# A change to a kernel

A Trainium2 kernel in raw Bass. Each change is traced through the code before it is run; then its result is given, and at the end why.

## The inputs

From the reference program:

~~~python
kernel_name = 'mk_seq_postln_d2_jaxref_r4_19a700'
~~~

The reference program's inputs, by name, type and shape:

~~~text
L0_attn_x: float32 [4, 2048, 256]
L0_attn_Wqkvg: float32 [1024, 256]
L0_attn_bqkvg: float32 [1024]
L0_attn_wave_frequency: float32 [16]
L0_attn_wave_damping: float32 [16]
L0_attn_wave_phase: float32 [16]
L0_attn_field_coupling: float32 [16, 16]
L0_attn_Wout: float32 [256, 256]
L0_attn_bout: float32 [256]
L0_ffn_sim_matrix: float32 [256, 16]
L0_ffn_gates: float32 [16]
L0_ffn_q_proj: float32 [16, 256, 64]
L0_ffn_k_proj: float32 [16, 256, 64]
L0_ffn_v_proj: float32 [16, 256, 64]
L0_ffn_o_proj: float32 [16, 64, 256]
L1_attn_W_in: float32 [256, 1024]
L1_attn_conv_w: float32 [512, 1, 4]
L1_attn_conv_b: float32 [512]
L1_attn_W_x: float32 [512, 32]
L1_attn_W_dt: float32 [512, 512]
L1_attn_b_dt: float32 [512]
L1_attn_A_log: float32 [16]
L1_attn_D: float32 [512]
L1_attn_W_out: float32 [512, 256]
L1_ffn_router_indices: int32 [512, 2]
L1_ffn_routing_weights: float32 [512, 8]
L1_ffn_gate_up_proj: float32 [8, 256, 512]
L1_ffn_gate_up_proj_bias: float32 [8, 512]
L1_ffn_down_proj: float32 [8, 256, 256]
L1_ffn_down_proj_bias: float32 [8, 256]
~~~

## The kernel

This version passes the check below. Parts that the changes do not touch are left out, as marked.

~~~python
import math
from contextlib import ExitStack
import concourse.bass as bass
from concourse import mybir
F32 = mybir.dt.float32
F32R = mybir.dt.float32r
BF16 = mybir.dt.bfloat16
I32 = mybir.dt.int32
ALU = mybir.AluOpType
ACT = mybir.ActivationFunctionType
AX = mybir.AxisListType
P = 128
BATCH, SEQ, D = 4, 2048, 256
TILES = SEQ // P
CHUNK = 512
CHUNKS = SEQ // CHUNK
KC = D // P
# ... lines 18 to 20 left out
EXPERTS, EHD = 16, 64
# ... lines 22 to 24 left out
MOE_E, MOE_TOK, MOE_F = 8, 512, 256
LIMIT, ALPHA = 7.0, 1.702
MASKED = -1e30
HALF = SEQ // 2
def build_program(nc, t, out):
    kpad = nc.dram_tensor("kernel_rows", (HEADS, 640), F32).ap()
    x2_dram = nc.dram_tensor("x_after_layer0", (BATCH, SEQ, D), F32).ap()
    x2T_dram = nc.dram_tensor("xT_after_layer0", (BATCH, D, SEQ), F32).ap()
    bc_dram = nc.dram_tensor("bc_rows", (2 * STATE, SEQ), F32).ap()
    top = ExitStack()
    with top:
        copies = {}
        def tile(stack, name, shape, dt=F32):
            copies[name] = copies.get(name, 0) + 1
            named = name if copies[name] == 1 else f"{name}_{copies[name]}"
            return stack.enter_context(nc.sbuf_tensor(named, shape, dt))
        sems = {}
        def sem(name):
            if name not in sems:
                sems[name] = nc.alloc_semaphore(name=name)
            return sems[name]
# ... lines 46 to 52 left out
        PS = top.enter_context(nc.psum_tensor("PS", [P, 8 * CHUNK], F32))
        def bank(i, n=1):
            return PS[:, i * CHUNK:(i + n) * CHUNK]
        ident = tile(top, "ident", [P, P])
        ones = tile(top, "ones", [P, P])
        eps_pow = tile(top, "eps_pow", [P, TILES])
        half_pow = tile(top, "half_pow", [P, TILES])
        def layer_norm(name, s, tok, xT=None, tiles=TILES, tr_bank=6, times=1):
# ... lines 61 to 67 left out
            class Steps:
# ... lines 69 to 71 left out
                def statistics(dve, g):
# ... lines 73 to 79 left out
                    if times == 2:
                        dve.tensor_scalar(var[:, 4 * g:4 * g + 4], mv[:, 4 * g:4 * g + 4, 1], 1.0 + EPS, EPS * EPS,
                                          ALU.mult, ALU.add).then_inc(var_ready, 1)
# ... lines 83 to 91 left out
                def scale(dve, g, to=None):
                    dve.wait_ge(rstd_ready, g + 1)
                    for i in range(4 * g, 4 * g + 4):
                        last = dve.tensor_scalar((tok if to is None else to)[:, i, :], tok[:, i, :], mv[:, i, 0:1], rstd[:, i:i + 1],
                                                 ALU.subtract, ALU.mult)
                    last.then_inc(norm_done, 1)
                @staticmethod
                def transpose(pe, g):
                    pe.wait_ge(norm_done, g + 1)
                    for p in (2 * g, 2 * g + 1):
                        if p >= 2:
                            pe.wait_ge(tr_copied, p - 1)
                        for k in range(KC):
                            for j in range(2):
                                o = bank(tr_bank + p % 2)[:, k * 256 + j * P:k * 256 + (j + 1) * P]
                                last = pe.transpose(o, tok[:, 2 * p + j, k * P:(k + 1) * P], ident[:, :])
                        last.then_inc(tr_ready, 1)
# ... lines 109 to 119 left out
            def _(pool):
                pool.memset(ident[:, :], 0.0)
                pool.memset(ones[:, :], 1.0)
                pool.memset(eps_pow[:, :], -0.5)
                pool.memset(half_pow[:, :], 0.5).then_inc(c0, 1)
                pool.wait_ge(c0, 1)
                pool.affine_select(out=ident[:, :], in_=ident[:, :], compare_op=ALU.not_equal, fill=1.0,
                                   base=0, pattern=[[-1, P]], channel_multiplier=1).then_inc(c1, 1)
        layer0(nc, t, out, top, tile, sem, sems, clear, release, bank, ident, ones, half_pow, layer_norm, kpad, x2_dram,
               x2T_dram)
        layer1(nc, t, out, top, tile, sem, sems, clear, bank, ident, ones, layer_norm, x2_dram, x2T_dram,
               bc_dram)
def layer0(nc, t, out, top, tile, sem, sems, clear, release, bank, ident, ones, half_pow, layer_norm, kpad, x2_dram,
           x2T_dram):
    with ExitStack() as L:
        wqkvg = tile(L, "wqkvg", [P, KC, 4 * D])
        wout = tile(L, "wout", [P, KC, D])
        wmoh = [tile(L, "wmoh_" + part, [P, KC, EXPERTS * QKV], F32R) for part in ("hi", "lo")]
        wo = [tile(L, "wo_" + part, [P, EXPERTS * EHD // P, D], F32R) for part in ("hi", "lo")]
        bq = tile(L, "bq", [P, 4 * KC])
        bg_half = tile(L, "bg_half", [P, KC])
# ... lines 141 to 147 stand in the diff
        xT = tile(L, "xT", [P, KC, SEQ])
        with ExitStack() as s:
            freq, damp, phase = (tile(s, n, [HEADS, 1]) for n in ("freq", "damp", "phase"))
            ti = tile(s, "ti", [HEADS, FIELD], I32)
            tf = tile(s, "tf", [HEADS, FIELD])
            ang = tile(s, "ang", [HEADS, FIELD])
# ... lines 154 to 160 left out
            sim = tile(s, "sim", [P, KC, EXPERTS])
            simsq = tile(s, "simsq", [P, KC, EXPERTS])
            simr = tile(s, "simr", [P, EXPERTS])
            gts = tile(s, "gts", [P, EXPERTS])
            wmoh_in = tile(s, "wmoh_in", [P, KC, EXPERTS * QKV])
            wo_in = tile(s, "wo_in", [P, EXPERTS * EHD // P, D])
# ... lines 167 to 171 left out
            with nc.Block() as block:
# ... lines 173 to 186 left out
                    sp.dma_start(kpad, krow[:, :]).then_inc(kst, 16)
                    sp.wait_ge(kst, 16)
                    sp.dma_start(toep[:, :, :], bass.AP(tensor=kpad.tensor, offset=0,
                                                        ap=[[1, P], [640, HEADS], [1, FIELD]])).then_inc(tl, 16)
                    sp.wait_ge(tl, 16)
                    sp.wait_ge(big, 16 * 6)
# ... lines 193 to 199 stand in the diff
                    pool.affine_select(out=causal[:, :], in_=causal[:, :], compare_op=ALU.is_ge, fill=MASKED,
                                       base=0, pattern=[[-1, P]], channel_multiplier=1).then_inc(c_mask, 1)
                    pool.wait_ge(v1, 7)
                    pool.tensor_tensor(simr[:, :], simr[:, :], half_pow[:, 0:EXPERTS], ALU.pow).then_inc(pw, 1)
                @block.scalar
                def _(act):
# ... lines 206 to 210 left out
                    act.activation(sm[:, 1:2], sm[:, 0:1], ACT.Exp, scale=-1.0).then_inc(a1, 1)
# ... lines 212 to 214 left out
                    act.activation(decay[:, :], tf[:, :], ACT.Exp, scale=sm[:, 3:4]).then_inc(a1, 1)
                    act.wait_ge(v1, 3)
                    act.activation(fc[:, :], fc[:, :], ACT.Exp, accum_out=sm[:, 6:7]).then_inc(a1, 1)
# ... lines 218 to 223 left out
                def _(dve):
# ... lines 225 to 231 left out
                    dve.tensor_scalar(sm[:, 3:4], sm[:, 3:4], -1.0, None, ALU.mult).then_inc(v1, 1)
                    dve.reduce_max(sm[:, 4:5], fc[:, :], axis=AX.X)
# ... lines 234 to 240 left out
                    dve.tensor_scalar(ang[:, :], tf[:, :], freq[:, :], phase[:, :], ALU.mult, ALU.add)
                    dve.drain()
                    dve.tensor_scalar(turns[:, :], ang[:, :], 1 / two_pi, 0.25, ALU.mult, ALU.add)
# ... lines 244 to 247 left out
                    for part in (hi, mid, lo):
                        dve.drain()
                        dve.scalar_tensor_tensor(ang[:, :], turns[:, :], -part, ang[:, :], ALU.mult, ALU.add)
# ... lines 251 to 257 left out
                    dve.tensor_scalar(fc[:, :], fc[:, :], sm[:, 6:7], 0.5, ALU.mult, ALU.mult)
                    dve.drain()
                    dve.tensor_copy(fcx[:, :, :], fc[:, :].unsqueeze(2).broadcast_to([HEADS, HEADS, HD]))\
                       .then_inc(v1, 1)
                    dve.wait_ge(a1, 6)
                    dve.tensor_tensor(decay[:, :], decay[:, :], ang[:, :], ALU.mult)
                    dve.drain()
                    dve.tensor_reduce(sm[:, 7:8], decay[:, :], AX.X, ALU.add, apply_absolute_value=True)
# ... lines 266 to 271 left out
                    dve.tensor_scalar(krow[:, P - 1:P - 1 + FIELD], decay[:, :], sm[:, 7:8], None, ALU.mult)\
                       .then_inc(v1, 1)
                    dve.tensor_tensor(simsq[:, :, :], sim[:, :, :], sim[:, :, :], ALU.mult)
                    dve.tensor_scalar(gate_sig[:, :], gate_sig[:, :], 0.5, 0.5, ALU.mult, ALU.add)
                    dve.tensor_reduce(dm[:, :], ident[:, :].rearrange("p (j d) -> p d j", d=HD), AX.X, ALU.add)\
                       .then_inc(sq_ready, 1)
                    dve.wait_ge(m1, 1)
                    dve.tensor_copy(simr[:, :], bank(0)[:, 0:EXPERTS]).then_inc(v1, 1)
# ... lines 280 to 284 left out
                    for k in range(KC):
                        dve.tensor_tensor(simn[:, k, 0:EXPERTS], sim[:, k, :], simr[:, :], ALU.mult)
                    dve.wait_ge(m1, 2)
                    for k in range(KC):
                        dve.tensor_tensor(cct[:, k, :].rearrange("p (i d) -> p i d", d=HD),
                                          bank(1 + k)[:, 0:HEADS].unsqueeze(2).broadcast_to([P, HEADS, HD]),
                                          dm[:, :].unsqueeze(1).broadcast_to([P, HEADS, HD]), ALU.mult)
# ... lines 292 to 296 left out
                def _(pe):
                    pe.wait_ge(sq_ready, 1)
                    for k in range(KC):
                        last = pe.matmul(bank(0)[:, 0:EXPERTS], ones[:, :], simsq[:, k, :],
                                         start=(k == 0), stop=(k == KC - 1))
                    last.then_inc(m1, 1)
                    fr = fcx[:, :, :].rearrange("i j d -> i (j d)")
                    for k in range(KC):
                        last = pe.matmul(bank(1 + k)[:, 0:HEADS], fr[:, k * P:(k + 1) * P],
                                         ident[0:HEADS, 0:HEADS], start=True, stop=True)
                    last.then_inc(m1, 1)
        outside = set(sems)
        tok = tile(L, "tok", [P, TILES, D])
        ss, rs = tile(L, "ss", [P, TILES]), tile(L, "rs", [P, TILES])
        with nc.Fori(0, BATCH) as b:
            with ExitStack() as s:
                wave_branch(nc, t, b, s, tile, sem, bank, ident, tok, xT, wqkvg, bq, bg_half, bout, wout, toep,
                            cct, layer_norm, simn, half_pow, ss, rs)
            with ExitStack() as s:
                head_mixture(nc, t, b, s, tile, sem, bank, ident, half_pow, tok, xT, wmoh, wo, simn, gate_sig, causal,
# ... lines 317 to 320 left out
def wave_branch(nc, t, b, s, tile, sem, bank, ident, tok, xT, wqkvg, bq, bg_half, bout, wout, toep, cct,
# ... lines 322 to 328 left out
    first = s.enter_context(ExitStack())
# ... lines 330 to 334 left out
    with nc.Block() as block:
        @block.sync
        def _(sp):
            sp.dma_start(tok[:, :, :], t["x"][b].rearrange("(i p) d -> p i d", p=P)).then_inc(sem("tok_in"), 16)
            sp.wait_ge(sem("tok_in"), 16)
        @block.gpsimd
        def _(pool):
            pool.memset(dpad[:, :, :, :], 0.0)
            pool.wait_ge(sem("tok_in"), 16)
            pool.tensor_tensor(tok[:, :, :], tok[:, :, :], bout[:, :].unsqueeze(1).broadcast_to([P, TILES, D]),
                               ALU.add)
        @block.tensor
        def _(pe):
            for u, (c, n) in enumerate(units):
                if u >= 2:
                    pe.wait_ge(used, u - 1)
                for kind in range(4):
                    m = kind * KC + c
                    for k in range(KC):
                        last = pe.matmul(bank(4 * (u % 2) + kind), wqkvg[:, k, m * P:(m + 1) * P],
                                         xT[:, k, n * CHUNK:(n + 1) * CHUNK], start=(k == 0), stop=(k == KC - 1))
                last.then_inc(proj, 1)
        @block.scalar
        def _(act):
            for u, (c, n) in enumerate(units):
                act.wait_ge(proj, u + 1)
                if u >= 2:
                    act.wait_ge(used, u - 1)
                w = u % 2
                q, k, g = bank(4 * w), bank(4 * w + 1), bank(4 * w + 3)
                act.activation(tmp[:, w, 0, :], q, ACT.Exp, bias=bq[:, c:c + 1])
                act.activation(tmp[:, w, 1, :], q, ACT.Relu, bias=bq[:, c:c + 1])
                act.activation(tmp[:, w, 2, :], k, ACT.Exp, bias=bq[:, KC + c:KC + c + 1])
                act.activation(tmp[:, w, 3, :], k, ACT.Relu, bias=bq[:, KC + c:KC + c + 1])
                act.activation(tmp[:, w, 4, :], g, ACT.Tanh, bias=bg_half[:, c:c + 1], scale=0.5)\
                   .then_inc(feat, 1)
        @block.vector
        def _(dve):
# ... lines 373 to 377 left out
            for u, (c, n) in enumerate(units):
# ... lines 379 to 384 left out
                dve.scalar_tensor_tensor(qg[:, c, at], tmp[:, w, 4, :], 1.0, qf[:, 0, :], ALU.add, ALU.mult)
                deposit = dep[:, c, :] if n == 0 else dep_late[:, w, :]
                dve.scalar_tensor_tensor(deposit, bank(4 * w + 2), bq[:, 2 * KC + c:2 * KC + c + 1],
                                         qf[:, 1, :], ALU.add, ALU.mult).then_inc(used, 1)
                dve.drain()
                dve.tensor_reduce(tail[:, c, n:n + 1], deposit[:, LAST if n == 0 else 0:CHUNK], AX.X, ALU.add)
# ... lines 391 to 393 left out
                if n == CHUNKS - 1:
                    dve.drain()
                    dve.tensor_reduce(dep[:, c, LAST:LAST + 1], tail[:, c, :], AX.X, ALU.add)
                    dve.drain()
                    reverse(c, FIELD // P - 1)
    tr, trc, cv, cvc, fcr = (sem(n) for n in ("dep_tr", "dep_copied", "conv_ready", "conv_copied", "field_ready"))
    wd, mm, su = sem("wave_done"), sem("wout_ready"), sem("wout_used")
    sr, sp_, lr = (sem(n) for n in ("norm_sums", "norm_root", "logits_mm"))
    first.close()
    sq = tile(s, "sq", [P, 2, D])
    ln1 = layer_norm("ln1", s, tok, xT)
    with nc.Block() as block:
        @block.tensor
        def _(pe):
            def logits(g):
                pe.wait_ge(ln1.copied, 2 * g + 2)
                for i in range(4 * g, 4 * g + 4):
                    for k in range(KC):
                        last = pe.matmul(bank(5)[:, i * EXPERTS:(i + 1) * EXPERTS], xT[:, k, i * P:(i + 1) * P],
                                         simn[:, k, 0:EXPERTS], start=(k == 0), stop=(k == KC - 1))
                last.then_inc(lr, 1)
            for sc in range(4):
                for c in range(KC):
                    last = pe.transpose(bank(sc)[:, c * P:(c + 1) * P], conv[:, c, sc * P:(sc + 1) * P], ident[:, :])
                last.then_inc(tr, 1)
# ... lines 419 to 449 left out
        def _(act):
            for c in range(KC):
                act.wait_ge(cv, c + 1)
                act.activation(conv[:, c, :], bank(4 + c), ACT.Copy).then_inc(cvc, 1)
            for g in range(TILES // 4):
                act.wait_ge(ln1.done, g + 1)
                for i in range(4 * g, 4 * g + 4):
                    if i >= 2:
                        act.wait_ge(sr, i - 1)
                    act.activation(sq[:, i % 2, :], tok[:, i, :], ACT.Square, accum_out=ss[:, i:i + 1])\
                       .then_inc(sr, 1)
                ln1.copy(act, g)
        @block.gpsimd
        def _(pool):
            def norm(g):
                w = slice(4 * g, 4 * g + 4)
                pool.wait_ge(sr, 4 * g + 4)
                pool.tensor_tensor(rs[:, w], ss[:, w], half_pow[:, w], ALU.pow).then_inc(sp_, 1)
            for g in range(TILES // 4):
                ln1.root(pool, g)
                if g >= 2:
                    norm(g - 2)
            norm(TILES // 4 - 2)
            norm(TILES // 4 - 1)
        @block.vector
        def _(dve):
            for sc in range(4):
                dve.wait_ge(tr, sc + 1)
# ... lines 478 to 481 left out
            for m in range(KC):
                dve.wait_ge(fcr, m + 1)
                dve.tensor_copy(lastg[:, m:m + 1], bank(6 + m)[:, LAST:LAST + 1])
                dve.tensor_tensor(qg[:, m, 0:LAST + 1], qg[:, m, 0:LAST + 1], bank(6 + m)[:, 0:LAST + 1], ALU.mult)
            dve.drain()
            for n in range(CHUNKS):
                at = slice(max(LAST + 1, n * CHUNK), (n + 1) * CHUNK)
                for m in range(KC):
                    op = dve.tensor_scalar(qg[:, m, at], qg[:, m, at], lastg[:, m:m + 1], None, ALU.mult)
# ... lines 491 to 494 left out
                    dve.tensor_tensor(tok[:, i, :], tok[:, i, :], bank(i % 5)[:, 0:D], ALU.add).then_inc(su, 1)
                ln1.statistics(dve, g)
                if g:
                    ln1.scale(dve, g - 1)
            ln1.scale(dve, TILES // 4 - 1)
def head_mixture(nc, t, b, s, tile, sem, bank, ident, half_pow, tok, xT, wmoh, wo, simn, gate_sig, causal, ident_bf,
# ... lines 501 to 506 stand in the diff
    k_lo = tile(heads, "k_lo", [P, SEQ], F32R)
    v = tile(heads, "v", [P, TILES, P])
    with ExitStack() as g:
        lg, ex, fb, rep = (tile(g, n, [P, TILES, EXPERTS]) for n in ("lg", "ex", "fb", "rep"))
        top8 = tile(g, "top8", [P, TILES, 8])
        best = tile(g, "best", [P, TILES])
# ... lines 513 to 516 left out
        qk = tile(g, "qk", [P, 2, 2, 2, EHD])
        kz = sem("k_lo_zeroed")
        xhi, xlo = (tile(g, n, [P, 2, KC, P], F32R) for n in ("xhi", "xlo"))
        SLABS = EXPERTS * QKV // CHUNK
# ... lines 521 to 527 left out
        with nc.Block() as block:
            @block.gpsimd
            def _(pool):
                pool.memset(v[:, :, EHD:P], 0.0)
                for i in range(TILES):
                    pool.wait_ge(hi, i + 1)
                    if i >= 2:
                        pool.wait_ge(pr, SLABS * (i - 1))
                    pool.tensor_tensor(xlo[:, i % 2, :, :], xT[:, :, i * P:(i + 1) * P],
                                       xhi[:, i % 2, :, :].bitcast(F32), ALU.subtract).then_inc(lo, 1)
                    if i == 1:
                        pool.memset(k_lo[:, :].bitcast(F32), 0.0).then_inc(kz, 1)
            @block.tensor
            def _(pe):
# ... lines 542 to 549 left out
                def logits(g):
                    for i in range(4 * g, 4 * g + 4):
                        at = (i - TILES // 2) * EXPERTS
                        for k in range(KC):
                            last = pe.matmul(bank(7)[:, at:at + EXPERTS], xT[:, k, i * P:(i + 1) * P],
                                             simn[:, k, 0:EXPERTS], start=(k == 0), stop=(k == KC - 1))
# ... lines 556 to 580 left out
            def _(dve):
                def low_parts(i):
# ... lines 583 to 586 left out
                    dve.tensor_tensor(q_parts[EHD:P, at], bank(6 + i % 2)[EHD:P, 0:P], q_parts[EHD:P, at].bitcast(F32),
                                      ALU.subtract)
                    dve.tensor_tensor(k_lo[0:EHD, at], bank(6 + i % 2)[0:EHD, P:2 * P], k_hi2[0:EHD, at].bitcast(F32),
                                      ALU.subtract).then_inc(ql, 1)
                def wide(a):
                    return a.unsqueeze(2).broadcast_to([P, TILES // 2, EXPERTS])
                def gating(half):
                    w = slice(half * TILES // 2, (half + 1) * TILES // 2)
                    dve.wait_ge(sp_, 2 * half + 2)
                    dve.tensor_scalar(rs[:, w], rs[:, w], 1e-12, None, ALU.max)
                    dve.drain()
                    dve.reciprocal(rs[:, w], rs[:, w])
                    dve.drain()
                    dve.wait_ge(lr, 2 * half + 2)
                    dve.tensor_tensor(lg[:, w, :], bank(5 + 2 * half)[:, 0:TILES // 2 * EXPERTS].rearrange("p (i e) -> p i e", e=EXPERTS),
                                      wide(rs[:, w]), ALU.mult).then_inc(lt, 1)
                    dve.drain()
                    dve.tensor_tensor(lg[:, w, :], lg[:, w, :],
                                      gate_sig[:, :].unsqueeze(1).broadcast_to([P, TILES // 2, EXPERTS]), ALU.subtract)\
# ... lines 606 to 620 left out
                    dve.tensor_tensor(fb[:, w, :], fb[:, w, :], wide(best[:, w]), ALU.mult)
                    dve.wait_ge(lx, half + 1)
                    dve.scalar_tensor_tensor(ex[:, w, :], lg[:, w, :], 0.0, ex[:, w, :], ALU.is_gt, ALU.mult)
# ... lines 624 to 626 left out
                    dve.tensor_reduce(ss[:, w], ex[:, w, :], AX.X, ALU.add)
                    dve.drain()
                    dve.reciprocal(ss[:, w], ss[:, w])
                    dve.drain()
                    dve.tensor_tensor(rw[:, w, :], ex[:, w, :], wide(ss[:, w]), ALU.mult).then_inc(gd, 1)
                gating(0)
                for i in range(TILES):
                    if i == 1:
                        gating(1)
                    for e in range(4, EXPERTS):
# ... lines 637 to 642 left out
                        op = dve.scalar_tensor_tensor(acc[:, i % 2, e % 4, :], expert(e), rw[:, i, e:e + 1],
                                                      acc[:, i % 2, e % 4, :], ALU.mult, ALU.add)
# ... lines 645 to 652 left out
                    dve.tensor_tensor(v[:, i, 0:EHD], acc2[:, 0, 2 * EHD:QKV], acc2[:, 1, 2 * EHD:QKV], ALU.add)
                    twice = [acc2[:, j, 0:2 * EHD].rearrange("p (w d) -> p w d", d=EHD).unsqueeze(2)
                             .broadcast_to([P, 2, 2, EHD]) for j in range(2)]
# ... lines 656 to 661 left out
            def _(act):
# ... lines 663 to 666 left out
                def weigh(i):
# ... lines 668 to 671 left out
                    for e in range(4):
                        if e in (0, 2):
                            act.wait_ge(pr, SLABS * i + expert_slab(e) + 1)
                        act.activation(acc[:, i % 2, e, :], expert(e), ACT.Copy, scale=rw[:, i, e:e + 1]).then_inc(pa, 1)
# ... lines 676 to 680 left out
                def exp_logits(half):
                    w = slice(half * TILES // 2, (half + 1) * TILES // 2)
                    act.wait_ge(le, half + 1)
                    act.activation(ex[:, w, :], lg[:, w, :], ACT.Exp).then_inc(lx, 1)
# ... lines 685 to 687 left out
                for i in range(TILES):
                    weigh(i)
                    if i + 2 < TILES:
                        round_x(i + 2)
                    if i == 0:
                        exp_logits(1)
                    if i:
# ... lines 695 to 704 stand in the diff
            "attn_used"))
        chunks = [(i, c, min(CHUNK, (i + 1) * P - c * CHUNK)) for i in range(TILES)
                  for c in range(-(-(i + 1) * P // CHUNK))]
        first = {i: min(n for n, x in enumerate(chunks) if x[0] == i) for i in range(TILES)}
        first[TILES] = len(chunks)
        with nc.Block() as block:
            @block.sync
            def _(sp):
# ... lines 713 to 718 stand in the diff
                    engine.wait_ge(tc_first, i + 1)
                else:
                    engine.wait_ge(tc, n - i)
            @block.tensor
            def _(pe):
                def scores(i):
                    tile_q = slice(i * P, (i + 1) * P)
                    for n in range(first[i], first[i + 1]):
                        _, c, keys = chunks[n]
                        if i and c < first[i] - first[i - 1]:
                            pe.wait_ge(pr, first[i - 1] + c + 1)
                        at = slice(c * CHUNK, c * CHUNK + keys)
                        pe.matmul(bank(c)[:, 0:keys], q_parts[:, tile_q], k_hi2[:, at], start=True, stop=False)
                        diagonal = n == first[i + 1] - 1
                        last = pe.matmul(bank(c)[:, 0:keys], q_parts[:, tile_q], k_lo[:, at], start=False,
                                         stop=not diagonal)
                        if diagonal:
                            last = pe.matmul(bank(c)[:, keys - P:keys], ident_bf[:, :], causal[:, :], start=False,
                                             stop=True)
                        last.then_inc(sr, 1)
                def values(n):
                    i, c, keys = chunks[n]
                    copied(pe, n)
                    if c == 0 and i >= 2:
                        pe.wait_ge(ou, i - 1)
                    for j in range(keys // P):
# ... lines 745 to 749 left out
                for i in range(TILES):
                    if i + 1 < TILES:
                        scores(i + 1)
                    for n in range(first[i], first[i + 1]):
                        _, c, keys = chunks[n]
                        pe.wait_ge(pr, n + 1)
                        if n >= 2:
# ... lines 757 to 763 stand in the diff
                            values(n - 1)
                values(len(chunks) - 1)
            @block.vector
            def _(dve):
                def maximum(i):
# ... lines 769 to 780 stand in the diff
                    dve.wait_ge(pr, first[i + 1])
                    dve.reduce_sum(dsum[:, i:i + 1], den[:, i, 0:first[i + 1] - first[i]], axis=AX.X)
                    dve.drain()
                    dve.reciprocal(dsum[:, i:i + 1], dsum[:, i:i + 1])
                    dve.drain()
                    dve.wait_ge(pv, first[i + 1])
                    dve.tensor_scalar(attn[:, i, :], bank(6 + i % 2)[:, 0:EHD], dsum[:, i:i + 1], None, ALU.mult)\
                       .then_inc(ou, 1)
                maximum(0)
                for i in range(TILES):
# ... lines 791 to 794 left out
                    for n in range(first[i] + 1, first[i + 1]):
                        keys = chunks[n][2]
                        dve.wait_ge(tr, n + 1)
                        if n >= 2:
                            dve.wait_ge(pv, n - 1)
                        dve.tensor_copy(probT[:, n % 2, 0:keys], bank(4 + n % 2)[:, 0:keys]).then_inc(tc, 1)
                result(TILES - 1)
            @block.scalar
            def _(act):
                for i in range(TILES):
# ... lines 805 to 811 stand in the diff
                    act.wait_ge(tr, n + 1)
                    if n >= 2:
                        act.wait_ge(pv, n - 1)
                    act.activation(probT[:, n % 2, 0:keys], bank(4 + n % 2)[:, 0:keys], ACT.Copy).then_inc(tc_first, 1)
# ... lines 816 to 825 stand in the diff
            @block.sync
            def _(sp):
                for g in range(TILES // 4):
                    rows = slice(4 * g * P, 4 * (g + 1) * P)
                    sp.wait_ge(ln2.done, g + 1)
                    sp.dma_start(x2_dram[b][rows, :].rearrange("(i p) d -> p i d", p=P),
                                 tok[:, 4 * g:4 * g + 4, :]).then_inc(st, 16)
                    sp.wait_ge(ln2.copied, 2 * g + 2)
                    sp.dma_start(x2T_dram[b].rearrange("(k p) n -> p k n", p=P)[:, :, rows],
                                 x2T[:, :, rows]).then_inc(st, 16)
                sp.wait_ge(st, 2 * 16 * TILES // 4)
            @block.gpsimd
            def _(pool):
# ... lines 839 to 848 stand in the diff
            @block.tensor
            def _(pe):
                def project(i):
                    pe.wait_ge(tc, 2 * i + 2)
                    if i >= 2:
                        pe.wait_ge(yu, i - 1)
                    for q, (x, part, k) in enumerate(passes):
                        last = pe.matmul(bank(4 + i % 2)[:, 0:D], x[:, i % 2, k, :], wo[part][:, k, :],
# ... lines 857 to 863 stand in the diff
                    for h in range(2):
                        for k in range(4 * h, 4 * h + 4):
                            last = pe.transpose(bank(2 * (i % 2) + h)[:, (k % 4) * P:(k % 4 + 1) * P],
                                                flat[:, k * P:(k + 1) * P], ident[:, :])
                        last.then_inc(tr, 1)
                    if i:
                        project(i - 1)
                    if i >= 9 and i % 4 == 1:
                        ln2.transpose(pe, (i - 9) // 4)
                project(TILES - 1)
                ln2.transpose(pe, 2)
                ln2.transpose(pe, 3)
            @block.vector
            def _(dve):
                def add(i):
                    dve.wait_ge(yr, i + 1)
                    dve.tensor_tensor(tok[:, i, :], tok[:, i, :], bank(4 + i % 2)[:, 0:D], ALU.add).then_inc(yu, 1)
                def low_parts(i):
                    for h in range(2):
                        dve.wait_ge(th, 2 * i + h + 1)
                        if i >= 2:
                            dve.wait_ge(yr, i - 1)
# ... lines 886 to 902 left out
            def _(act):
                for i in range(TILES):
                    for h in range(2):
                        act.wait_ge(tr, 2 * i + h + 1)
                        if i >= 2:
                            act.wait_ge(yr, i - 1)
                        act.activation(mix_hi[:, i % 2, 4 * h:4 * h + 4, :],
                                       bank(2 * (i % 2) + h).rearrange("p (k n) -> p k n", k=4),
                                       ACT.Copy).then_inc(th, 1)
                    if i >= 9 and i % 4 == 1:
                        ln2.copy(act, (i - 9) // 4)
                ln2.copy(act, 2)
                ln2.copy(act, 3)
def layer1(nc, t, out, top, tile, sem, sems, clear, bank, ident, ones, layer_norm, x2_dram, x2T_dram, bc_dram):
    with ExitStack() as L:
        kept = tile(L, "kept", [P, MOE_TOK // P, D])
        with ExitStack() as W:
# ... lines 920 to 928 left out
            xT = tile(W, "x2T", [P, KC, SEQ])
# ... lines 930 to 932 left out
            with nc.Block() as block:
                @block.sync
                def _(sp):
                    for dst, w in ((w_x_in, t["W_in"][:, 0:INNER]), (w_z, t["W_in"][:, INNER:2 * INNER]),
                                   (w_dt, t["W_dt"]), (w_x, t["W_x"])):
                        sp.dma_start(dst[:, :, :], w.rearrange("(k p) n -> p k n", p=P)).then_inc(ld, 16)
                    with nc.allow_non_contiguous_dma(reason="vectors, once"):
                        sp.dma_start(cw[:, :, :], t["conv_w"].rearrange("(m p) j -> p m j", p=P)).then_inc(ld, 16)
                        for dst, name in ((cb, "conv_b"), (bdt, "b_dt"), (dskip, "D")):
                            sp.dma_start(dst[:, :], t[name].rearrange("(m p) -> p m", p=P)).then_inc(ld, 16)
                    sp.dma_start(a_neg[:, :], t["A_log"].partition_broadcast(P)).then_inc(ld, 16)
                    for half in range(2):
                        at = slice(half * HALF, (half + 1) * HALF)
                        sp.dma_start(xT[:, :, at], x2T_dram[BATCH - 1].rearrange("(k p) n -> p k n", p=P)[:, :, at])\
                          .then_inc(first_xT[half], 16)
                @block.scalar
                def _(act):
                    act.wait_ge(ld, 16 * 9)
                    act.activation(a_neg[:, :], a_neg[:, :], ACT.Exp).then_inc(av, 1)
                    act.mul(cw[:, :, :], cw[:, :, :], 0.5)
                    act.mul(cb[:, :], cb[:, :], 0.5)
                    act.mul(w_x[:, :, STATE:2 * STATE], w_x[:, :, STATE:2 * STATE], 0.5)
                @block.vector
                def _(dve):
                    dve.wait_ge(av, 1)
                    dve.tensor_scalar(a_neg[:, :], a_neg[:, :], -1.0, None, ALU.mult)
                    for m in range(KI):
                        dve.tensor_scalar(skip[:, m, :], ident[:, :], dskip[:, m:m + 1], 0.5, ALU.mult, ALU.mult)
            with ExitStack() as s:
                u = tile(s, "u", [P, KI, SEQ])
                dt = tile(s, "dt", [P, KI, SEQ])
                dtu = tile(s, "dtu", [P, KI, SEQ])
# ... lines 965 to 987 left out
                        def _(sp):
                            J.sync(sp)
                            J.stored(sp)
                        @block.gpsimd
                        def _(pool):
                            J.gpsimd(pool)
                        @block.tensor
                        def _(pe):
                            J.tensor(pe)
                        @block.scalar
                        def _(act):
                            J.scalar(act)
                        @block.vector
                        def _(dve):
                            J.vector(dve)
# ... lines 1003 to 1010 left out
                            def _(sp):
                                S.sync(sp)
                                O.sync(sp)
                                J.sync(sp)
                                J.stored(sp)
                            @block.gpsimd
                            def _(pool):
                                S.gpsimd(pool)
                                J.gpsimd(pool)
                                O.gpsimd(pool)
                            @block.tensor
                            def _(pe):
                                S.tensor(pe, O)
                                O.tensor(pe)
                                J.tensor(pe)
                            @block.scalar
                            def _(act):
                                S.scalar(act, O)
                                O.scalar(act)
                                J.scalar(act)
                            @block.vector
                            def _(dve):
                                S.vector(dve)
                                O.vector(dve)
                                J.vector(dve)
# ... lines 1036 to 1041 left out
                        def _(sp):
                            S.sync(sp)
                            O.sync(sp)
                            O.stored(sp)
                        @block.gpsimd
                        def _(pool):
                            S.gpsimd(pool)
                            O.gpsimd(pool)
                        @block.tensor
                        def _(pe):
                            S.tensor(pe, O)
                            O.tensor(pe)
                        @block.scalar
                        def _(act):
                            S.scalar(act, O)
                            O.scalar(act)
                        @block.vector
                        def _(dve):
                            S.vector(dve)
                            O.vector(dve)
                            O.last_scale(dve)
# ... lines 1063 to 1066 left out
def projection(nc, tile, sem, bank, ident, xT, w_x_in, w_dt, w_x, cw, cb, bdt, a_neg, bc_dram, u, dt, dtu, b_cols,
# ... lines 1068 to 1073 left out
    th = hc[:, :, :, :].rearrange("p a m n -> p a (m n)")
    pr, cp, cv, tr, uu, z = (sem(n) for n in (
# ... lines 1076 to 1083 left out
    class Steps:
# ... lines 1085 to 1187 left out
        def scalar(act):
# ... lines 1189 to 1201 left out
            def tanh(v):
                act.wait_ge(cv, v + 1)
                act.activation(th[:, v % 2, :], xc[:, v % 3, :], ACT.Tanh).then_inc(tr, 1)
# ... lines 1205 to 1216 left out
            def exp_ln(v):
# ... lines 1218 to 1220 left out
                act.activation(x, x, ACT.Exp).then_inc(ln, 1)
# ... lines 1222 to 1264 left out
        def vector(dve):
# ... lines 1266 to 1274 left out
            def silu(v):
                half, m = units[v]
                dve.wait_ge(tr, v + 1)
                dve.scalar_tensor_tensor(u[:, m, half * HALF:(half + 1) * HALF], th[:, v % 2, :], 1.0,
                                         xc[:, v % 3, :], ALU.add, ALU.mult).then_inc(uu, 1)
# ... lines 1280 to 1284 left out
            def softplus(v):
# ... lines 1286 to 1291 left out
                dve.tensor_tensor(dtu[:, m, at], dt[:, m, at], u[:, m, at], ALU.mult).then_inc(dd, 1)
# ... lines 1293 to 1311 left out
def selective_scan(nc, sem, bank, ident, tok, u, dt, dtu, b_cols, turned0, skip, a_neg, bc_dram, kept, da, h, hc, c_sb,
# ... lines 1313 to 1327 left out
    xt, xd, pd, br, dr, sd, sv, hr, yr, yd = (sem(n) for n in (
# ... lines 1329 to 1335 left out
    class Steps:
# ... lines 1337 to 1339 left out
        def tensor(pe, after):
# ... lines 1341 to 1369 left out
            def gather(s_, j):
# ... lines 1371 to 1385 left out
                op.then_inc(yr, 1)
# ... lines 1387 to 1409 left out
        def scalar(act, after):
# ... lines 1411 to 1423 left out
            def decay(s_):
# ... lines 1425 to 1427 left out
                act.activation(da[:, s_ % 2, :, :], dt[:, :, span(q)], ACT.Exp, scale=a_neg[:, n:n + 1]).then_inc(dr, 1)
# ... lines 1429 to 1433 left out
            def keep_y(q):
                act.wait_ge(yr, 2 * N * (q + 1))
# ... lines 1436 to 1453 left out
        def gpsimd(pool):
            for s_ in range(S):
# ... lines 1456 to 1459 left out
                for j in range(2):
                    p = 2 * s_ + j
                    pool.wait_ge(sd, KI * s_ + 2 * j + 2)
                    if p >= 3:
                        pool.wait_ge(yr, p - 2)
# ... lines 1465 to 1468 left out
        def vector(dve):
            for s_, (q, n) in enumerate(steps):
                for m in range(KI):
# ... lines 1472 to 1478 left out
                    first = state[:, n, m:m + 1] if q else 0.0
                    dve.tensor_tensor_scan(h[:, s_ % 2, m, :], da[:, s_ % 2, m, :],
                                           fill_bank(("b", s_, m)), first, ALU.mult, ALU.add).then_inc(sd, 1)
    return Steps
def output(nc, b, ahead, g, tile, sem, bank, ident, tok, xT, w_z, w_x_in, w_out, w_in_dram, w_out_dram, dt, dtu, turned0,
# ... lines 1484 to 1486 left out
    th = dtu[:, :, (CHUNKS - 1) * CHUNK:CHUNKS * CHUNK].rearrange("p (w j) n -> p w j n", w=2)
    xT_in = [sem(f"next_x2T{half}") for half in range(2)]
    pr, tr, yt, zu, mm, su, st = (sem(n) for n in ("z_proj", "z_tanh", "y_turned", "z_used", "out_mm",
                                                       "out_used", "out_stored"))
    loaded = [sem(f"tok2_in{n}") for n in range(CHUNKS)]
# ... lines 1492 to 1497 left out
    class Steps:
# ... lines 1499 to 1550 left out
        def z_tanh(act, u):
# ... lines 1552 to 1554 left out
            act.activation(th[:, u % 2, :, :], bank(Z + 2 * (u % 2), 2).rearrange("p (j n) -> p j n", j=2),
                           ACT.Tanh, scale=0.5).then_inc(tr, 1)
# ... lines 1557 to 1563 left out
        def vector(dve):
            def gate(u):
                n, h = units[u]
                at = slice(n * CHUNK, (n + 1) * CHUNK)
                dve.wait_ge(tr, u + 1)
# ... lines 1569 to 1573 left out
                dve.tensor_tensor(dt[:, 2 * h:2 * h + 2, at], th[:, u % 2, :, :],
                                  bank(YB, 2).rearrange("p (j n) -> p j n", j=2), ALU.mult).then_inc(zu, 1)
# ... lines 1576 to 1598 left out
        def sync(sp):
# ... lines 1600 to 1613 left out
            for g in range(TILES // 4):
                sp.wait_ge(ln34.done, g + 1)
                sp.dma_start(out[b][4 * g * P:4 * (g + 1) * P, :].rearrange("(i p) d -> p i d", p=P),
                             tok[:, 4 * g:4 * g + 4, :]).then_inc(st, 16)
        @staticmethod
        def stored(sp):
            sp.wait_ge(st, 16 * TILES // 4)
    return Steps
def experts(nc, t, out, s, tile, sem, bank, ident, ones, tok, layer_norm):
    MT = MOE_TOK // P
    GU = 2 * MOE_F
    st = sem("moe_out_stored")
# ... lines 1626 to 1641 left out
    th = tile(s, "moe_th", [P, 2, KC, MOE_TOK])
    inter = tile(s, "inter", [P, 2, KC, MOE_TOK])
    inter_hi, inter_lo = (tile(s, "inter_" + part, [P, 3, KC, MOE_TOK], F32R) for part in ("hi", "lo"))
    ld, tr, xh, xl = sem("moe_loaded"), sem("x3_tr"), sem("x3_hi"), sem("x3_lo")
# ... lines 1646 to 1649 left out
    with nc.Block() as block:
        @block.sync
        def _(sp):
            with nc.allow_non_contiguous_dma(reason="biases, once"):
                sp.dma_start(gub[:, :, :, :].rearrange("p e g k -> p (e g k)"),
                             t["gate_up_bias"].rearrange("(x p) -> p x", p=P)).then_inc(ld, 16)
            sp.dma_start(ri[:, :, :], t["router_indices"].rearrange("(i p) k -> p i k", p=P)).then_inc(ld, 16)
            sp.dma_start(rwt[:, :, :], t["routing_weights"].rearrange("(i p) e -> p i e", p=P)).then_inc(ld, 16)
            for e in range(MOE_E):
                sp.dma_start(gup[:, e, :, :], t["gate_up"][e].rearrange("(k p) n -> p k n", p=P)).then_inc(el[e], 16)
                sp.dma_start(down[:, e, :, :], t["down"][e].rearrange("(k p) n -> p k n", p=P)).then_inc(el[e], 16)
                if e == 0:
                    sp.dma_start(db[:, :], t["down_bias"]).then_inc(ld, 16)
            sp.wait_ge(ln5.done, 1)
            sp.dma_start(out[0, 0:MOE_TOK, :].rearrange("(i p) d -> p i d", p=P), tok[:, 0:MT, :]).then_inc(st, 16)
            sp.wait_ge(st, 16)
# ... lines 1666 to 1690 left out
        def _(pe):
# ... lines 1692 to 1694 left out
            last.then_inc(tr, 1)
# ... lines 1696 to 1739 left out
        def _(act):
# ... lines 1741 to 1751 left out
            act.wait_ge(tr, 1)
# ... lines 1753 to 1757 left out
            for e in range(MOE_E):
                act.wait_ge(gm, e + 1)
                act.activation(th[:, e % 2, :, :], gate[:, e % 2, :, :], ACT.Tanh, scale=ALPHA / 2).then_inc(gt, 1)
# ... lines 1761 to 1764 left out
        def _(dve):
# ... lines 1766 to 1779 left out
            dve.scalar_tensor_tensor(cnt[:, :, :], cnt[:, :, :], 0.5, rwt[:, :, :], ALU.mult, ALU.mult).then_inc(rt, 1)
# ... lines 1781 to 1785 left out
            def collect(e):
                for i in range(MT):
                    dve.wait_ge(dr, MT * (e + 1) + i + 1)
                    dve.scalar_tensor_tensor(tok[:, i, :], bank(4 + i)[:, 0:D], cnt[:, i, e:e + 1], tok[:, i, :],
                                             ALU.mult, ALU.add).then_inc(du, 1)
            for e in range(MOE_E):
# ... lines 1792 to 1810 left out
                dve.tensor_tensor(inter[:, w, :, :], gate[:, w, :, :], up[:, w, :, :], ALU.mult).then_inc(ir, 1)
# ... lines 1812 to 1868 left out
~~~

## The check

Each version is built for the chip and then run in the instruction-level simulator with its race detector on. The run must end, and the outputs must be finite and agree with the reference within bounds. A version can fail by a data race, a semaphore race, a deadlock, NaN or inf, wrong values, a read of memory that it has not written, or a refusal by the build. The simulator fills memory that was never written with NaN and refuses most reads of bytes that still belong to an earlier tile. The race detector takes semaphore waits and drains, with what follows from them, as order. Queue order serves between TensorE's matmuls and transposes, except in the row-tile case below; on another engine it does not order a compute instruction's write after an earlier compute instruction's read, whatever the distance. It also counts as data races, when nothing orders them, two engines on one PSUM bank and 32-partition quadrant, reads included; two matmuls from different row tiles of one tiling mode into one bank and quadrant; and two Pool instructions in which different Q7 cores both read or both write the same 16 partitions, the cores being counted from each operand's start partition. A wait on an engine's compute instruction covers its earlier compute instructions. Most reads of SBUF or PSUM bytes last written under another tensor's name are refused, padding included.

## Change 1, to the kernel above

~~~diff
--- before.py
+++ after.py
@@ -141,7 +141,7 @@
         bout = tile(L, "bout", [P, D])
         toep = tile(L, "toep", [P, HEADS, FIELD])
         cct = tile(L, "cct", [P, KC, D])
-        simn = tile(L, "simn", [P, KC, P])
+        simn = tile(L, "simn", [P, KC, EXPERTS])
         gate_sig = tile(L, "gate_sig", [P, EXPERTS])
         causal = tile(L, "causal", [P, P], BF16)
         ident_bf = tile(L, "ident_bf", [P, P], BF16)
@@ -193,7 +193,6 @@
                 @block.gpsimd
                 def _(pool):
                     pool.iota(ti[:, :], pattern=[[1, FIELD]], base=0, channel_multiplier=0).then_inc(iota_ready, 1)
-                    pool.memset(simn[:, :, EXPERTS:P], 0.0)
                     pool.memset(krow[:, :], 0.0)
                     pool.memset(causal[:, :], 0.0).then_inc(c_zero, 1)
                     pool.wait_ge(c_zero, 1)
@@ -501,6 +500,12 @@
                  ss, rs, layer_norm, x2_dram, x2T_dram):
     rw = tile(s, "rw", [P, TILES, EXPERTS])
     attn = tile(s, "attn", [P, TILES, EHD])
+    mix = tile(s, "mix", [P, 2, EXPERTS, EHD])
+    mixed = sem("mix_ready")
+    def spread(pool, i):
+        pool.tensor_tensor(mix[:, i % 2, :, :],
+                           attn[:, i, :].unsqueeze(1).broadcast_to([P, EXPERTS, EHD]),
+                           rw[:, i, :].unsqueeze(2).broadcast_to([P, EXPERTS, EHD]), ALU.mult).then_inc(mixed, 1)
     heads = s.enter_context(ExitStack())
     q_parts = tile(heads, "q_parts", [P, SEQ], F32R)
     k_hi2 = tile(heads, "k_hi2", [P, SEQ], F32R)
@@ -695,10 +700,11 @@
                         round_qk(i - 1)
                 round_qk(TILES - 1)
     with ExitStack() as g:
-        prob = tile(g, "prob", [P, 2, SEQ])
+        prob_even, prob_odd = tile(g, "prob_even", [P, SEQ - P]), tile(g, "prob_odd", [P, SEQ])
+        prob = [prob_even, prob_odd]
         probT = tile(g, "probT", [P, 2, CHUNK])
-        mx, den = tile(g, "mx", [P, TILES, CHUNKS]), tile(g, "den", [P, TILES, CHUNKS])
-        mneg, dsum = tile(g, "mneg", [P, TILES]), tile(g, "dsum", [P, TILES])
+        mx, den = tile(g, "mx", [P, 2, CHUNKS]), tile(g, "den", [P, TILES, CHUNKS])
+        mneg, dsum = ss, rs
         scale = 1.0 / math.sqrt(EHD)
         sr, mr, pr, tr, tc, tc_first, pv, ou = (sem(n) for n in (
             "scores_ready", "max_ready", "probs_ready", "probs_tr", "probs_copied", "first_probs_copied", "pv_done",
@@ -713,6 +719,11 @@
                 sp.dma_start(xT[:, :, :], t["xT"][(b + 1) % BATCH].rearrange("(k p) n -> p k n", p=P))\
                   .then_inc(sem("next_xT"), 16)
                 sp.wait_ge(sem("next_xT"), 16)
+            @block.gpsimd
+            def _(pool):
+                for i in range(2):
+                    pool.wait_ge(ou, i + 1)
+                    spread(pool, i)
             def copied(engine, n):
                 i, c, _ = chunks[n]
                 if c == 0:
@@ -757,7 +768,7 @@
                             copied(pe, n - 2)
                         for j in range(keys // P):
                             a = c * CHUNK + j * P
-                            last = pe.transpose(bank(4 + n % 2)[:, j * P:(j + 1) * P], prob[:, i % 2, a:a + P],
+                            last = pe.transpose(bank(4 + n % 2)[:, j * P:(j + 1) * P], prob[i % 2][:, a:a + P],
                                                 ident[:, :])
                         last.then_inc(tr, 1)
                         if n:
@@ -769,12 +780,12 @@
                     for n in range(first[i], first[i + 1]):
                         _, c, keys = chunks[n]
                         dve.wait_ge(sr, n + 1)
-                        dve.reduce_max(mx[:, i, c:c + 1], bank(c)[:, 0:keys], axis=AX.X)
-                    dve.drain()
-                    top = mx[:, i, 0:1]
+                        dve.reduce_max(mx[:, i % 2, c:c + 1], bank(c)[:, 0:keys], axis=AX.X)
+                    dve.drain()
+                    top = mx[:, i % 2, 0:1]
                     if first[i + 1] - first[i] > 1:
                         top = mneg[:, i:i + 1]
-                        dve.reduce_max(top, mx[:, i, 0:first[i + 1] - first[i]], axis=AX.X)
+                        dve.reduce_max(top, mx[:, i % 2, 0:first[i + 1] - first[i]], axis=AX.X)
                         dve.drain()
                     dve.tensor_scalar(mneg[:, i:i + 1], top, -scale, None, ALU.mult).then_inc(mr, 1)
                 def result(i):
@@ -805,7 +816,7 @@
                     act.wait_ge(mr, i + 1)
                     for n in range(first[i], first[i + 1]):
                         _, c, keys = chunks[n]
-                        act.activation(prob[:, i % 2, c * CHUNK:c * CHUNK + keys], bank(c)[:, 0:keys], ACT.Exp,
+                        act.activation(prob[i % 2][:, c * CHUNK:c * CHUNK + keys], bank(c)[:, 0:keys], ACT.Exp,
                                        bias=mneg[:, i:i + 1], scale=scale, accum_out=den[:, i, c:c + 1])\
                            .then_inc(pr, 1)
                     n, keys = first[i], chunks[first[i]][2]
@@ -816,10 +827,9 @@
     heads.close()
     with ExitStack() as g:
         x2T = tile(g, "x2T_out", [P, KC, SEQ])
-        mix = tile(g, "mix", [P, 2, EXPERTS, EHD])
         mix_hi, mix_lo = (tile(g, n, [P, 2, 8, P], F32R) for n in ("mix_hi", "mix_lo"))
-        mr, tr, th, tc, yr, yu, st = (sem(n) for n in (
-            "mix_ready", "mix_tr", "mix_hi_ready", "mix_lo_ready", "o_ready", "o_used", "x2_stored"))
+        tr, th, tc, yr, yu, st = (sem(n) for n in (
+            "mix_tr", "mix_hi_ready", "mix_lo_ready", "o_ready", "o_used", "x2_stored"))
         passes = [(x, part, k) for k in range(8) for x, part in ((mix_hi, 0), (mix_hi, 1), (mix_lo, 0))]
         ln2 = layer_norm("ln2", g, tok, x2T)
         with nc.Block() as block:
@@ -839,10 +849,7 @@
                 for i in range(TILES):
                     if i >= 2:
                         pool.wait_ge(tr, 2 * i - 2)
-                    pool.tensor_tensor(mix[:, i % 2, :, :],
-                                       attn[:, i, :].unsqueeze(1).broadcast_to([P, EXPERTS, EHD]),
-                                       rw[:, i, :].unsqueeze(2).broadcast_to([P, EXPERTS, EHD]), ALU.mult)\
-                        .then_inc(mr, 1)
+                        spread(pool, i)
                     if i >= 6 and i % 4 == 2:
                         ln2.root(pool, (i - 6) // 4)
                 ln2.root(pool, TILES // 4 - 1)
@@ -857,7 +864,7 @@
                                          start=(q == 0), stop=(q == len(passes) - 1))
                     last.then_inc(yr, 1)
                 for i in range(TILES):
-                    pe.wait_ge(mr, i + 1)
+                    pe.wait_ge(mixed, i + 1)
                     if i >= 2:
                         pe.wait_ge(tc, 2 * i - 2)
                     flat = mix[:, i % 2, :, :].rearrange("p e d -> p (e d)")
~~~

### Trace

1. Hunks in order.
- `simn` goes from `[P, KC, P]` to `[P, KC, EXPERTS]`.
- Pool's memset of `simn[:, :, EXPERTS:P]` goes.
- `mix` (8192 B a partition), semaphore `mix_ready` (now `mixed`) and helper `spread` move to the top of `head_mixture`.
- `prob` becomes `prob_even` (1920 columns) and `prob_odd` (2048).
- `mx` shrinks to two rows; `mneg, dsum = ss, rs`.
- A Pool body in the attention block waits on `ou` and runs `spread` for tiles 0 and 1.
- The transpose, `maximum` and Exp follow the new indices.
- The last block loses its own `mix` and `mr`; Pool spreads only for i >= 2; TensorE waits on `mixed`.

2. `simn`. Does anything printed need columns 16 to 127? The writer is `simn[:, k, 0:EXPERTS]` on DVE; both `logits` helpers read `simn[:, k, 0:EXPERTS]`. The removed memset carried no increment and had no wait of its own. Its neighbours, the iota with `iota_ready` and the memsets of `krow` and `causal`, touch other tiles, and `c_zero` stays on the causal memset. Lines 542 to 549 are left out; no printed line reads the padding.

3. `prob_even` width. The largest even tile is i = 14, with 15*128 = 1920 keys. Its chunks are 512, 512, 512, 384, and the last slice is 1536:1920, exactly the end. Tile 15 uses `prob_odd`, ending at 2048. For i = 0 the slice is 0:128. The transpose reads `a:a + P` with a up to c*512 + keys - 128, so for i = 14 it reads 1792:1920, all written by the Exp of that tile. Index `i % 2` selects the same parity as before, so the reuse distance of two tiles and its waits stand.

4. `mx` with two rows. Can the write of `mx[:, 0, 0]` in `maximum(2)` overtake the read in `maximum(0)`? Queue order on DVE does not settle a write after a read. In `maximum(0)` there is one chunk, so `top = mx[:, 0, 0:1]` is read by the `tensor_scalar` into `mneg`, after the drain. `maximum(1)` then writes row 1 and runs `dve.drain()`, which covers that earlier `tensor_scalar`. Only afterwards does `maximum(2)` write row 0. For a middle case, i = 6 reads row 0 columns 0:2 with `reduce_max` and drains directly; `maximum(7)` drains again before `maximum(8)`. For i = 15 four columns of row 1 are written and read. Columns stale from tile i-2 are overwritten before the read, since the count of chunks never falls. The drain in the intervening `maximum` closes the question.

5. `mneg` on `ss`. Who still needs `ss`? The gating block reads it in `dve.reciprocal(ss[:, w], ss[:, w])` and in the product giving `rw`, which increments `gd`. Both lie in the earlier `nc.Block`. The second gating half runs at i == 1, followed by fourteen more tiles whose printed handshakes (`hi`, `lo`, `pr`, `ql`) fill the block. The attention block is a later Block, and the kernel already moves tiles such as `v`, `q_parts` and `rw` from one block to the next by that boundary. Within attention, DVE writes column i, then increments `mr`; ScalarE waits `mr >= i + 1` and reads column i as bias. Columns differ between tiles, so no reuse arises. In the following batch ScalarE rewrites each `ss` column by `accum_out` before Pool reads it, waiting `sr >= 4 * g + 4`.

6. `dsum` on `rs`. The gating readers end with `wide(rs[:, w])`, followed by a drain. In `result(i)` the reduce, reciprocal and scale are separated by drains and touch column i only. The following batch's Pool `pow` writes all four slices anew. `layer_norm` receives neither tile and works with `mv` and `rstd`. Shapes match: [P, 16] in fp32 for both.

7. Early `spread`. For i = 0, Pool waits `ou >= 1`, the increment on the write of `attn[:, 0, :]`; for i = 1, `ou >= 2`. Only DVE increments `ou`, in order. `rw` comes from the gating block. Pool writes `mix` rows 0 and 1, 1024 fp32 each. Every operand is SBUF, so GpSimd never touches PSUM, which the Trainium skill's PSUM page forbids. Both instructions start at partition 0, so each core stays on its own 16 partitions; their outputs differ and neither reads the other's. DVE meanwhile writes later columns of `attn`, a disjoint region. The `xT` DMA on sync touches neither. Pool's wait cannot form a cycle, since nothing in the block waits on Pool.

8. Does `mix` from the earlier batch collide with the new early write? TensorE's last reads of rows 0 and 1 are tiles 14 and 15 in the last block of that batch; DVE evacuates their products through `tr`, `th`, `tc`, `yr` in the same block, and later blocks intervene before attention runs again. `mix` is allocated on `s` before `heads`, so `heads.close()` leaves it alive and no tile of the last block can land on it.

9. Counts on `mixed`. The attention block gives 2. The last block adds one for each i = 2..15, giving 16. TensorE waits i + 1: tile 0 needs 1 and tile 1 needs 2, both already there; tile 2 needs 3; tile 15 needs 16. Before each write Pool waits `tr >= 2 * i - 2`: at i = 2 it is 2, both halves of tile 0; at i = 9 it is 16, tile 7 done; at i = 15 it is 28, tile 13 done. Is `mix_ready` reset per batch? It is first requested after `outside = set(sems)`, as before, so it belongs to the same group as `ou` and `mix_tr`. The clearing lines 317 to 320 are left out; `head_mixture` is not passed `clear`, and no printed line between the two blocks clears.

10. Names. `mr` in the last block would now mean `max_ready`, but its printed wait was replaced by `mixed`. `spread` captures `mix`, `attn`, `rw` and `mixed`, none rebound. The `ln2.root` calls at i = 6, 10, 14 stay outside the `if i >= 2`, so their order holds.

11. Space. Gating grows by 8192 - 896 = 7296 B. Attention grows by 8192 - 512 - 224 - 128 - 896 = 6432 B. The last block falls by 896 B. Part of the tile list and HEADS are left out, so an exact total cannot be formed. The large printed tiles (weights about 76 KB, `xT` and `tok` 32 KB, heads 32 KB, the attention tiles about 20 KB, `toep` up to perhaps 32 KB) come to roughly 195 KB against about 208 KiB usable.

12. Weighing. No fault is met on the printed path. The riskiest new access is Pool's early write of `mix` with its read of `attn`, closed by `pool.wait_ge(ou, i + 1)` and, for the later slots, `pool.wait_ge(tr, 2 * i - 2)`. The two-row `mx` is closed by the drain in the intervening `maximum`. The residual risk is space and unseen lines. The forecast is that the version passes.

Verdict before the run: it passes the check (chance of passing: 88 in 100).

### Result

The version passed the check. It also gave the right result on a Trainium2 chip.

## Why change 1 passed

A near version failed with a semaphore race:

~~~text
SemaphoreRace: Activation (I-3403) waits for semaphore $152 max_ready >= 4, which can be met by Pool (I-2524) (incremented it to 4) and also by DVE (I-3089) (incremented it to 5): on hardware the wait may pass after either.
~~~

From that version to this one:

~~~diff
--- before.py
+++ after.py
@@ -502,9 +502,9 @@
     attn = tile(s, "attn", [P, TILES, EHD])
     mix = tile(s, "mix", [P, 2, EXPERTS, EHD])
-    mr = sem("mix_ready")
+    mixed = sem("mix_ready")
     def spread(pool, i):
         pool.tensor_tensor(mix[:, i % 2, :, :],
                            attn[:, i, :].unsqueeze(1).broadcast_to([P, EXPERTS, EHD]),
-                           rw[:, i, :].unsqueeze(2).broadcast_to([P, EXPERTS, EHD]), ALU.mult).then_inc(mr, 1)
+                           rw[:, i, :].unsqueeze(2).broadcast_to([P, EXPERTS, EHD]), ALU.mult).then_inc(mixed, 1)
     heads = s.enter_context(ExitStack())
     q_parts = tile(heads, "q_parts", [P, SEQ], F32R)
@@ -865,5 +865,5 @@
                     last.then_inc(yr, 1)
                 for i in range(TILES):
-                    pe.wait_ge(mr, i + 1)
+                    pe.wait_ge(mixed, i + 1)
                     if i >= 2:
                         pe.wait_ge(tc, 2 * i - 2)
~~~

The easiest place to break is the semaphore name inside `spread`. Python looks up a closure's variable when the function is called. In `head_mixture`, `sr, mr, pr, tr, tc, tc_first, pv, ou = (sem(n) for n in (` binds `mr` to `max_ready` after `spread` is defined and before the Pool body of the attention block calls it.

The near version began with `mr = sem("mix_ready")` and ended `spread` with `.then_inc(mr, 1)`. Its early calls therefore incremented `max_ready`. The message shows this: Pool (I-2524) raised it to 4 and DVE (I-3089) to 5, while Activation (I-3403) waited for >= 4. That is `act.wait_ge(mr, i + 1)` at i = 3. Pool's increment could stand in for DVE's, so the wait no longer proved that the needed `mneg` column was written.

Here `mixed = sem("mix_ready")` has a name that nothing printed rebinds. `max_ready` gets only DVE's increments from `maximum`. `mix_ready` gets two from Pool in the attention block and fourteen in the last block, which match `pe.wait_ge(mixed, i + 1)` up to 16. Late binding is a rule of Python, seen in the code; the ambiguous wait is the rule in the message.

The trace in hindsight. The forecast was right. Step 10 decided it: `spread` captures `mixed`, which is not rebound, while `mr` comes to mean `max_ready`. Step 9's counts recount correctly: 2 + 14 = 16, and the `tr` waits 2, 16 and 28.

Step 11's listed tiles "come to roughly 195 KB": the figures it gives, 76 + 32 + 32 + 20 + 32, add to 192 KB, and `mix`, `attn` and `rw` are not in that list. The build's acceptance settles the space doubt.

Step 11 rested on left-out tiles and a guess for `toep`, step 2 partly on lines 542 to 549, and step 9 on unseen clearing lines. The pass settles that these hide no failure the check can see.

To carry over. When a helper closure is moved above other assignments in the same function and called after them, check every name that it captures for a later rebinding, semaphore handles above all, and count who increments each semaphore at the time of each call.
